# A change to a kernel

A Trainium2 kernel in Tile. Each change is traced through the code before it is run; then its result is given, and at the end why.

## The reference

~~~python
import numpy as np
import jax
import jax.numpy as jnp
def _softmax(x, axis=-1):
    return jax.nn.softmax(x, axis=axis)
def _gelu(x):
    return jax.nn.gelu(x, approximate=True)
def _silu(x):
    return jax.nn.silu(x)
def _sigmoid(x):
    return jax.nn.sigmoid(x)
def _layernorm(x, axis=-1, eps=1e-5):
    m = jnp.mean(x, axis=axis, keepdims=True)
    v = jnp.var(x, axis=axis, keepdims=True)
    return (x - m) / jnp.sqrt(v + eps)
def _scatter_add(tgt, idx, src, axis=0):
    return tgt.at[idx].add(src)
def _segment_sum(src, seg, n):
    return jax.ops.segment_sum(src, seg, n)
kernel_name = 'mk_rec_standalone_d1_rec_d1349f'
def setup_inputs(seed: int = 0):
    np.random.seed(seed)
    _w = jnp.asarray
    def _rec_inputs():
        import jax
        import jax.numpy as jnp
        _rk = jax.random.key(seed)
        r_inputs = 7.22013e-05 + 1.00017 * jax.random.normal(jax.random.fold_in(_rk, 1), (1024, 32, 128), jnp.float32)
        return r_inputs
    r_inputs = _rec_inputs()
    def _L0_rec_setup():
        import jax, jax.numpy as jnp
        import numpy as np
        import itertools
        FIELD_SIZE = 32
        EMBED_SIZE = 128
        _pairs = np.array(list(itertools.combinations(range(FIELD_SIZE), 2)), dtype=np.int32)
        I_IDX = jnp.asarray(_pairs[:, 0])
        J_IDX = jnp.asarray(_pairs[:, 1])
        key = jax.random.key(seed)
        k1, k2 = jax.random.split(key)
        B = 2048
        P = FIELD_SIZE * (FIELD_SIZE - 1) // 2
        inputs = jax.random.normal(k1, (B, FIELD_SIZE, EMBED_SIZE), dtype=jnp.float32)
        W = jax.random.normal(k2, (P, EMBED_SIZE, EMBED_SIZE), dtype=jnp.float32) * (1.0 / np.sqrt(EMBED_SIZE))
        return {'inputs': inputs, 'W': W}
    _L0_rec_all = _L0_rec_setup()
    _L0_rec_in = {k: v for k, v in _L0_rec_all.items() if k in ('W', )}
    del _L0_rec_all
    return {
        "r_inputs": r_inputs,
        "L0_rec_W": _L0_rec_in["W"],
    }
def reference(r_inputs, L0_rec_W):
    import jax
    import jax.numpy as jnp
    def _L0_rec_ref(inputs, W):
        import jax, jax.numpy as jnp
        import numpy as np
        import itertools
        FIELD_SIZE = 32
        EMBED_SIZE = 128
        _pairs = np.array(list(itertools.combinations(range(FIELD_SIZE), 2)), dtype=np.int32)
        I_IDX = jnp.asarray(_pairs[:, 0])
        J_IDX = jnp.asarray(_pairs[:, 1])
        v_i = inputs[:, I_IDX, :]
        v_j = inputs[:, J_IDX, :]
        transformed = jnp.einsum('bpd,ped->bpe', v_i, W)
        return transformed * v_j
    y = _L0_rec_ref(r_inputs, L0_rec_W)
    return y
~~~

## The kernel

This version passes the check below.

~~~python
from contextlib import ExitStack
import concourse.bass as bass
import concourse.tile as tile
from concourse import mybir
from concourse._compat import with_exitstack
F32 = mybir.dt.float32
F32R = mybir.dt.float32r
ALU = mybir.AluOpType
P = 128
NF = 32
NQ = NF * (NF - 1) // 2
BT = 1024
HB = 512
WC = 4
EPS = 2.0**-12
NATIVE = 5
LAG = 3
def _pairs():
    return [(i, j) for i in range(NF - 2, -1, -1) for j in range(i + 1, NF)]
@with_exitstack
def kernel_body(
    ctx: ExitStack,
    tc: tile.TileContext,
    xt: bass.AP,
    wt: bass.AP,
    out: bass.AP,
):
    nc = tc.nc
    pairs = _pairs()
    nchunk = NQ // WC
    xpool = ctx.enter_context(tc.tile_pool(name="x", bufs=1))
    spool = ctx.enter_context(tc.tile_pool(name="xs", bufs=2))
    rpool = ctx.enter_context(tc.tile_pool(name="wr", bufs=4))
    wpool = ctx.enter_context(tc.tile_pool(name="ws", bufs=3))
    tpool = ctx.enter_context(tc.tile_pool(name="tmp", bufs=2))
    opool = ctx.enter_context(tc.tile_pool(name="o", bufs=6))
    ppool = ctx.enter_context(tc.tile_pool(name="ps", bufs=8, space=bass.MemoryType.PSUM))
    x_sb = {}
    def load_x(f, pieces=1, eng=None):
        x_sb[f] = xpool.tile([P, BT], F32, tag=f"x{f}", name=f"x_{f}")
        s = BT // pieces
        for k in range(pieces):
            (eng or nc.sync).dma_start(out=x_sb[f][:, k * s : (k + 1) * s], in_=xt[:, f, k * s : (k + 1) * s])
    w_raw = {}
    def load_w(c, splits=(0, WC)):
        w_raw[c] = rpool.tile([P, WC, P], F32, tag="w", name=f"w_{c}")
        for a, b in zip(splits, splits[1:]):
            nc.sync.dma_start(out=w_raw[c][:, a:b, :], in_=wt[:, c * WC + a : c * WC + b, :])
    w_s = {}
    def split_w(c):
        raw = w_raw[c].rearrange("p q e -> p (q e)")
        h, l, d = [wpool.tile([P, WC * P], F32R, tag=t, name=f"{t}_{c}") for t in ("wh", "wl", "wd")]
        hs = tpool.tile([P, WC * P], F32, tag="t", name=f"whs_{c}")
        nc.scalar.mul(h, raw, 1.0 - 2.0**-13)
        nc.gpsimd.tensor_tensor(l, raw, h.bitcast(F32), ALU.subtract)
        nc.gpsimd.tensor_scalar(hs, h.bitcast(F32), EPS, 1.0, ALU.mult, ALU.mult)
        nc.gpsimd.tensor_tensor(d, l.bitcast(F32), hs, ALU.subtract)
        w_s[c] = (h, l, d)
    x_s = {}
    def split_x(f):
        h, l, d = [spool.tile([P, BT], F32R, tag=t, name=f"{t}_{f}") for t in ("xh", "xl", "xd")]
        for a in range(0, BT, HB):
            s = slice(a, a + HB)
            ls = tpool.tile([P, HB], F32, tag="t", name=f"xls_{f}_{a}")
            nc.scalar.mul(h[:, s], x_sb[f][:, s], 1.0 - 2.0**-13)
            nc.gpsimd.tensor_tensor(ls, x_sb[f][:, s], h[:, s].bitcast(F32), ALU.subtract)
            nc.gpsimd.tensor_scalar(l[:, s], ls, 1.0 / EPS, 1.0, ALU.mult, ALU.mult)
            nc.gpsimd.tensor_tensor(d[:, s], h[:, s].bitcast(F32), l[:, s].bitcast(F32), ALU.subtract)
        x_s[f] = (h, l, d)
    nq0 = NATIVE * (NATIVE + 1) // 2
    c0 = nq0 // WC
    load_w(0, (0, 1, WC))
    load_x(NF - 2, 2, nc.scalar)
    load_x(NF - 1, 2, nc.scalar)
    load_x(NF - 3)
    load_w(1)
    for f in (NF - 4, NF - 5):
        load_x(f)
    load_w(2)
    po, ots = {}, {}
    ctx.enter_context(tc.manual_schedule())
    def first(u):
        q, h = divmod(u, 2)
        i, c = pairs[q][0], q // WC
        r = slice(q % WC * P, (q % WC + 1) * P)
        s = slice(h * HB, (h + 1) * HB)
        po[u] = ppool.tile([P, HB], F32, tag="po", name=f"po_{u}")
        if q < nq0:
            nc.tensor.matmul(po[u], w_raw[c][:, q % WC, :], x_sb[i][:, s], start=True, stop=True)
        else:
            for t in (0, 1):
                nc.tensor.matmul(po[u], w_s[c][t][:, r], x_s[i][t][:, s], start=t == 0, stop=t == 1)
            nc.scalar.mul(po[u], po[u], 1.0 + EPS)
    def second(u):
        q, h = divmod(u, 2)
        i, j = pairs[q]
        r = slice(q % WC * P, (q % WC + 1) * P)
        s = slice(h * HB, (h + 1) * HB)
        if q >= nq0:
            nc.tensor.matmul(
                po[u], w_s[q // WC][2][:, r], x_s[i][2][:, s], start=False, stop=True, skip_group_check=True
            )
        if h == 0:
            ots[q] = opool.tile([P, BT], F32, tag="ot", name=f"ot_{q}")
        nc.vector.tensor_tensor(ots[q][:, s], po.pop(u), x_sb[j][:, s], ALU.mult)
        if q >= NQ - 2:
            nc.sync.dma_start(out=out[q, :, s], in_=ots[q][:, s])
        elif h == 1:
            nc.sync.dma_start(out=out[q], in_=ots[q])
    for u in range(2 * NQ + LAG):
        if u < 2 * NQ:
            q = u // 2
            i, j = pairs[q]
            c = q // WC
            if u % (2 * WC) == 0:
                if c + 3 < nchunk:
                    load_w(c + 3)
                for k in [c + 2] if c > 0 else [0, 1, 2]:
                    if c0 <= k < nchunk:
                        split_w(k)
            if u % 2 == 0 and j == i + 1:
                f = i - 4 if i < NF - 2 else NF - 6
                if f >= 0:
                    load_x(f)
                if 0 <= i - 1 < NF - 1 - NATIVE:
                    split_x(i - 1)
            first(u)
        if u >= LAG:
            second(u - LAG)
def kernel(**inputs):
    import numpy as _np
    import concourse.bacc as _bacc
    from concourse.bass_utils import run_bass_kernel_spmd as _run
    perm = _np.array([i * (2 * NF - 1 - i) // 2 + j - i - 1 for i, j in _pairs()])
    x = _np.asarray(inputs["r_inputs"])
    w = _np.asarray(inputs["L0_rec_W"])
    xt = _np.ascontiguousarray(x.transpose(2, 1, 0))
    wt = _np.ascontiguousarray(w[perm].transpose(2, 0, 1))
    nc = _bacc.Bacc("TRN2", target_bir_lowering=False, num_devices=1)
    arrays, args = {}, []
    for name, a in (("xt", xt), ("wt", wt)):
        arrays[f"in_{name}_dram"] = a
        args.append(nc.dram_tensor(f"in_{name}_dram", a.shape, mybir.dt.from_np(a.dtype), kind="ExternalInput").ap())
    args.append(nc.dram_tensor("out_0_dram", (NQ, P, BT), F32, kind="ExternalOutput").ap())
    with tile.TileContext(nc) as tc:
        kernel_body(tc, *args)
    r = _run(nc, [arrays], core_ids=[0])
    got = r.results[0]["out_0_dram"]
    y = _np.empty((BT, NQ, P), _np.float32)
    y[:, perm, :] = got.transpose(2, 0, 1)
    return y
~~~

## The check

Each version is built for the chip and then run in the instruction-level simulator with its race detector on. The run must end, and the outputs must be finite and agree with the reference within bounds. A version can fail by a data race, a semaphore race, a deadlock, NaN or inf, wrong values, a read of memory that it has not written, or a refusal by the build. The simulator fills memory that was never written with NaN and refuses most reads of bytes that still belong to an earlier tile. Tile gives a tile its slot at its first write; tiles of one tag take their slots in the order in which the code first writes them, while other ready work may be reordered; a deadlock over slots is found when the kernel is built.

## Change 1, to the kernel above

~~~diff
--- before.py
+++ after.py
@@ -15,6 +15,8 @@
 EPS = 2.0**-12
 NATIVE = 5
 LAG = 3
+WLEAD = 4
+XLEAD = 3
 def _pairs():
     return [(i, j) for i in range(NF - 2, -1, -1) for j in range(i + 1, NF)]
 @with_exitstack
@@ -30,10 +32,10 @@
     nchunk = NQ // WC
     xpool = ctx.enter_context(tc.tile_pool(name="x", bufs=1))
     spool = ctx.enter_context(tc.tile_pool(name="xs", bufs=2))
-    rpool = ctx.enter_context(tc.tile_pool(name="wr", bufs=4))
+    rpool = ctx.enter_context(tc.tile_pool(name="wr", bufs=5))
     wpool = ctx.enter_context(tc.tile_pool(name="ws", bufs=3))
     tpool = ctx.enter_context(tc.tile_pool(name="tmp", bufs=2))
-    opool = ctx.enter_context(tc.tile_pool(name="o", bufs=6))
+    opool = ctx.enter_context(tc.tile_pool(name="o", bufs=5))
     ppool = ctx.enter_context(tc.tile_pool(name="ps", bufs=8, space=bass.MemoryType.PSUM))
     x_sb = {}
     def load_x(f, pieces=1, eng=None):
@@ -57,28 +59,37 @@
         nc.gpsimd.tensor_tensor(d, l.bitcast(F32), hs, ALU.subtract)
         w_s[c] = (h, l, d)
     x_s = {}
-    def split_x(f):
-        h, l, d = [spool.tile([P, BT], F32R, tag=t, name=f"{t}_{f}") for t in ("xh", "xl", "xd")]
-        for a in range(0, BT, HB):
-            s = slice(a, a + HB)
-            ls = tpool.tile([P, HB], F32, tag="t", name=f"xls_{f}_{a}")
-            nc.scalar.mul(h[:, s], x_sb[f][:, s], 1.0 - 2.0**-13)
-            nc.gpsimd.tensor_tensor(ls, x_sb[f][:, s], h[:, s].bitcast(F32), ALU.subtract)
-            nc.gpsimd.tensor_scalar(l[:, s], ls, 1.0 / EPS, 1.0, ALU.mult, ALU.mult)
-            nc.gpsimd.tensor_tensor(d[:, s], h[:, s].bitcast(F32), l[:, s].bitcast(F32), ALU.subtract)
-        x_s[f] = (h, l, d)
+    def split_x(f, a):
+        if a == 0:
+            x_s[f] = [spool.tile([P, BT], F32R, tag=t, name=f"{t}_{f}") for t in ("xh", "xl", "xd")]
+        s = slice(a, a + HB)
+        h, l, d = [t[:, s] for t in x_s[f]]
+        ls = tpool.tile([P, HB], F32, tag="t", name=f"xls_{f}_{a}")
+        nc.scalar.mul(h, x_sb[f][:, s], 1.0 - 2.0**-13)
+        nc.gpsimd.tensor_tensor(ls, x_sb[f][:, s], h.bitcast(F32), ALU.subtract)
+        nc.gpsimd.tensor_scalar(l, ls, 1.0 / EPS, 1.0, ALU.mult, ALU.mult)
+        nc.gpsimd.tensor_tensor(d, h.bitcast(F32), l.bitcast(F32), ALU.subtract)
     nq0 = NATIVE * (NATIVE + 1) // 2
     c0 = nq0 // WC
+    first_q = {i: q for q, (i, j) in reversed(list(enumerate(pairs)))}
+    todo = []
+    for c in range(c0, nchunk):
+        todo.append(((c - 2) * WC + 1, max(c * WC, nq0), lambda c=c: split_w(c)))
+    for i in range(NF - 2 - NATIVE, -1, -1):
+        for a in range(0, BT, HB):
+            todo.append((first_q[i + 1] + 1 if i < NF - 3 - NATIVE else 2, first_q[i], lambda i=i, a=a: split_x(i, a)))
+    todo.sort(key=lambda t: t[1])
     load_w(0, (0, 1, WC))
     load_x(NF - 2, 2, nc.scalar)
     load_x(NF - 1, 2, nc.scalar)
     load_x(NF - 3)
     load_w(1)
-    for f in (NF - 4, NF - 5):
+    for f in range(NF - 4, NF - 4 - XLEAD, -1):
         load_x(f)
-    load_w(2)
+    for c in range(2, WLEAD):
+        load_w(c)
+    ctx.enter_context(tc.manual_schedule())
     po, ots = {}, {}
-    ctx.enter_context(tc.manual_schedule())
     def first(u):
         q, h = divmod(u, 2)
         i, c = pairs[q][0], q // WC
@@ -108,25 +119,22 @@
         elif h == 1:
             nc.sync.dma_start(out=out[q], in_=ots[q])
     for u in range(2 * NQ + LAG):
+        q = u // 2
+        if u % (2 * WC) == 0 and q // WC + WLEAD < nchunk:
+            load_w(q // WC + WLEAD)
         if u < 2 * NQ:
-            q = u // 2
             i, j = pairs[q]
-            c = q // WC
-            if u % (2 * WC) == 0:
-                if c + 3 < nchunk:
-                    load_w(c + 3)
-                for k in [c + 2] if c > 0 else [0, 1, 2]:
-                    if c0 <= k < nchunk:
-                        split_w(k)
-            if u % 2 == 0 and j == i + 1:
-                f = i - 4 if i < NF - 2 else NF - 6
-                if f >= 0:
-                    load_x(f)
-                if 0 <= i - 1 < NF - 1 - NATIVE:
-                    split_x(i - 1)
+            if u % 2 == 0 and j == i + 1 and 0 <= i - 2 - XLEAD:
+                load_x(i - 2 - XLEAD)
             first(u)
         if u >= LAG:
             second(u - LAG)
+        if u % 2 == 1:
+            ready = [t for t in todo if t[0] <= q]
+            if ready:
+                ready[0][2]()
+                todo.remove(ready[0])
+    assert not todo
 def kernel(**inputs):
     import numpy as _np
     import concourse.bacc as _bacc
~~~

### Trace

1. Hunks in order.
 - Constants `WLEAD = 4` and `XLEAD = 3` are added.
 - `wr` goes from 4 to 5 buffers (tag `w`, 2048 B each per partition). `o` goes from 6 to 5 (tag `ot`, 4096 B each).
 - `split_x(f, a)` now handles one 512-column half. The tiles `xh`, `xl`, `xd` are made at `a == 0` and kept as a list.
 - `first_q` and a sorted `todo` list of (ready q, deadline q, closure) are added.
 - The prologue loads x 28, 27, 26 and w 2, 3. `manual_schedule` is entered just before `po, ots`.
 - The loop issues `load_w(c+4)` and `load_x(i-5)`, and runs one `todo` item after each odd u. `assert not todo` closes it.

2. Space per partition, in bytes: x 32·4096 = 131072; xs 3·2·4096 = 24576; wr 5·2048 = 10240; ws 3·3·2048 = 18432; tmp 2·2048 = 4096; o 5·4096 = 20480. The total is 208896, which is 204 KiB. The earlier total was 210944. The Trainium skill's SBUF page gives about 208 KiB usable, and the new total is 2048 B lower than the passing one.

3. Names and closures. `reversed(list(enumerate(pairs)))` lets the smallest q win, so with k = 30-i, `first_q[i]` = k(k+1)/2: 0 for 30, 15 for 25, 21 for 24, 28 for 23, 465 for 0. The lambdas bind `c=c` and `i=i, a=a`, so no late binding occurs. The sort uses `t[1]` only, and Python's sort is stable, so half 0 precedes half 1 of one field. `remove` compares integers and function objects, which is legal.

4. Are x fields loaded before use? The prologue gives 30, 31, 29, 28, 27, 26. In the loop i=30 (q=0) loads 25, i=29 (q=1) loads 24, i=28 (q=3) loads 23, and i=5 loads 0. Native matmuls (q<15) use i = 30..26, all from the prologue. `x_sb[j]` has j>i, so it was loaded earlier. Every field 0..31 is loaded once into its own tag.

5. Raw weights: `load_w(c+4)` runs at u = 8c and takes the slot of w_{c-1}.
 - First trip: w_4 at u=0 takes the fifth slot, which is free.
 - u=8: w_5 takes the slot of w_0, whose last native read is `first(7)`.
 - u=32: w_8 takes the slot of w_3. Its last native read is q=14, u=29, and its split comes earlier if the schedule below holds.
 - Middle: w_{c-1} has split deadline q=4(c-1), before u=8c.
 - Last: c=119 loads w_123. At u=992, q//4=124 and 128<124 is false, so nothing is loaded.
 Each reuse follows its readers in program order, and Tile supplies the waits.

6. Could `todo` miss a deadline, leaving `w_s[c]` missing or half an x split unwritten? First trips by hand:
 - q=2 (u=5): x25 half 0, loaded at u=0. q=3: x25 half 1. q=4: x24 half 0, loaded at u=2.
 - q=5: w3 is ready at (3-2)·4+1=5 and sorts first with deadline 15. q=6: x24 half 1.
 - q=9: w4 (deadline 16). q=13: w5 (deadline 20). q=17: w6.
 `first(30)` at q=15 reads `w_s[3]` and `x_s[25]`, both written by u=11. `first(42)` at q=21 reads `x_s[24]`, done at u=13.
 - i=23: ready 22, deadline 28, six slots q=22..27. w7 is ready at 21 and w8 at 25, so q=21 is w7, q=22 and 23 are the x23 halves, and q=25 is w8.

7. Later trips: each w item has seven slots, one per four q. Each row of length at least 7 brings two x items with window k-1. The load is at most 1/4+2/7 per slot, below one, and the list serves the earliest deadline first. Last ones: x0 is ready at first_q[1]+1=436 with deadline 465; w123 is ready at 485 with deadline 492. The list empties and the assertion holds. An item with deadline D runs at u = 2D-1 at the latest, and `first(2D)` comes after it.

8. Slot order for `ws` with 3 buffers: split_w(c) reuses w_s[c-3], whose last reader is `second` of q=4(c-3)+3, half 1. That is unit 8c-17, executed at u = 8c-14. The split is earliest at q=4c-7, so at u = 8c-13. For c=6: last read at u=34, split at u=35. The margin is one trip, on the right side, so no manual-order deadlock arises.

9. Slot order for `xs` with 2 buffers: split_x(i) reuses x_s[i+2]. With F = first_q[i+1], the last unit of row i+2 is 2F-1 and its `second` is at u = 2F+2. The split is earliest at u = 2F+3. For i=23: F=21, last read u=44, split earliest u=45. Exempting 25 and 24 (ready 2) is harmless because both take fresh slots.

10. Is the split tile read while its second half is unwritten? Each `first(u)` reads only half h, and both halves are done before the deadline by steps 6 and 7. `second` reads `x_s[i][2]`, index 2 of the list, which is `xd`. `h, l, d = [t[:, s] ...]` yields the same slices, and `.bitcast(F32)` was already applied to slices. The values written are unchanged.

11. Temporary tag `t` has 2 buffers of [P, 512] F32 for both users. Its writers and readers are on gpsimd in program order, and each tile ends its use inside its own split. GpSimd still touches no PSUM operand.

12. Output ring of 5: `ots[q]` is written at second(2q) and waits for the store of q-5, issued on sync earlier in program order. Sync items ahead of that store are loads, whose own waits point to still earlier work (step 5), and earlier stores, which wait for products computed earlier. No cycle appears; the cost is only time.

13. PSUM: `po` keeps 8 buffers with at most 4 live units. The start matmul, ScalarE scaling in place and the `start=False` matmul keep their order per tile. The Trainium skill's PSUM page says ScalarE writes leave the `has_written` bits alone, so the third product accumulates onto the scaled sum. No other matmul touches that bank between them, since each tile is one 2 KiB bank and the new items add no matmuls.

14. Weighing: no fault was found. The riskiest new access is the split_w(c) write over w_s[c-3], one trip after its last reader, closed by the ready value `(c - 2) * WC + 1`. The x reuse is closed likewise by `first_q[i + 1] + 1`. The forecast is that the version passes.

Verdict before the run: it passes the check (chance of passing: 95 in 100).

### Result

The version passed the check. It also gave the right result on a Trainium2 chip.

## Why change 1 passed

A near version deadlocked:

~~~text
DeadlockException: Deadlock detected!
Tile xh_23_297 (needed by I-301, InstActivation from kernel.py::68) is waiting for a slot of tag 'xh' of pool 'xs' (bufs=2); all of that tag's slots are held by xh_24_174, xh_25_125.
If the tiles on a line above must be live at the same time, raise bufs= for their tag or give some of them another tag.
  line 153, in kernel: with tile.TileContext(nc) as tc:
~~~

From that version to this one:

~~~diff
--- before.py
+++ after.py
@@ -75,8 +75,8 @@
     todo = []
     for c in range(c0, nchunk):
-        todo.append(((c - 2) * WC, max(c * WC, nq0), lambda c=c: split_w(c)))
+        todo.append(((c - 2) * WC + 1, max(c * WC, nq0), lambda c=c: split_w(c)))
     for i in range(NF - 2 - NATIVE, -1, -1):
         for a in range(0, BT, HB):
-            todo.append((first_q.get(i + 2, nq0) if i < NF - 3 - NATIVE else 2, first_q[i], lambda i=i, a=a: split_x(i, a)))
+            todo.append((first_q[i + 1] + 1 if i < NF - 3 - NATIVE else 2, first_q[i], lambda i=i, a=a: split_x(i, a)))
     todo.sort(key=lambda t: t[1])
     load_w(0, (0, 1, WC))
~~~

The tightest places are the rings of `xs` (bufs=2) and `ws` (bufs=3) under `manual_schedule`: a split written before the code has issued the last reader of the tile it replaces waits for a slot, and that slot cannot come free if the reader depends on work written behind the waiting split on its engine.

The passing version's ready value `first_q[i + 1] + 1` puts the first half of field 23 at q=22, u=45. The last reader of `x_s[25]` is unit 41, run by `second` at u=44.

The near version used `first_q.get(i + 2, nq0)`, which is 15 for i=23. No other item was ready with an earlier deadline, so that split ran at q=15, u=31. Field 25 was then still to be read by `first` up to u=41 and `second` up to u=44. The message agrees: `xh_23_297`, needed by an InstActivation (the `nc.scalar.mul` that writes `h`), waits while `xh_24_174` and `xh_25_125` hold both slots.

The other edited line likewise puts each `ws` split after the last read of the tile it replaces. With `(c - 2) * WC`, `split_w(6)` would come at u=33, before the u=34 read of chunk 3; with `+ 1` it comes at u=35. The message names only `xh`. For field 23 the slot count and code order give the wait, and the message confirms it.

The trace in hindsight. The forecast was right. Step 9 decided it, with step 8 for the weights: last reads at u=44 and u=34, splits at u=45 and u=35, all recounted from `LAG = 3` and the ready values. The space sum of 208896 bytes, the loads up to chunk 123 and the early todo order also recount correctly. Step 7 argues the deadlines by a load rate rather than listing every trip; the passing build, with `assert not todo`, settles that the list emptied, and the passed check settles that no split was missing when read. The chip result was reported right as well. No step rested on left-out lines.

To carry over. When work that writes ring-buffered tiles is moved to a ready/deadline list under a manual schedule, compute the loop trip of each tile's earliest write and of the last read of the tile `bufs` places before it, including the lag of the delayed reader. A ready value one row too early is enough for a slot deadlock when the last reader depends on work written behind the waiting write on its engine.
